# A change to a kernel

A Trainium2 kernel in raw Bass. Each change is traced through the code before it is run; then its result is given, and at the end why.

## The inputs

From the reference program:

~~~python
kernel_name = 'mk_flamingo_gated_d1_seqx_r4_5b9086'
~~~

The reference program's inputs, by name, type and shape:

~~~text
x: float32 [4, 512, 256]
ctx_1024: float32 [4, 512, 256]
g_xattn: float32 [1]
g_ffn: float32 [1]
L0_xattn_Wq: float32 [256, 256]
L0_xattn_bq: float32 [256]
L0_xattn_Wk: float32 [256, 256]
L0_xattn_bk: float32 [256]
L0_xattn_Wv: float32 [256, 256]
L0_xattn_bv: float32 [256]
L0_xattn_Wo: float32 [256, 256]
L0_xattn_bo: float32 [256]
L0_ffn_q_node_w: float32 [15, 256]
L0_ffn_q_node_b: float32 [15]
L0_ffn_q_w1: float32 [16, 256, 64]
L0_ffn_q_b1: float32 [16, 64]
L0_ffn_q_w2: float32 [16, 64, 256]
L0_ffn_q_b2: float32 [16, 256]
L0_ffn_k_node_w: float32 [15, 256]
L0_ffn_k_node_b: float32 [15]
L0_ffn_k_w1: float32 [16, 256, 64]
L0_ffn_k_b1: float32 [16, 64]
L0_ffn_k_w2: float32 [16, 64, 256]
L0_ffn_k_b2: float32 [16, 256]
L0_ffn_v_node_w: float32 [15, 256]
L0_ffn_v_node_b: float32 [15]
L0_ffn_v_w1: float32 [16, 256, 64]
L0_ffn_v_b1: float32 [16, 64]
L0_ffn_v_w2: float32 [16, 64, 256]
L0_ffn_v_b2: float32 [16, 256]
~~~

## The kernel

This version passes the check below. Parts that the changes do not touch are left out, as marked.

~~~python
import concourse.bass as bass
from concourse import mybir
from contextlib import ExitStack
F32 = mybir.dt.float32
BF16 = mybir.dt.bfloat16
I32 = mybir.dt.int32
ALU = mybir.AluOpType
ACT = mybir.ActivationFunctionType
AX = mybir.AxisListType
P = 128
B, S, D = 4, 512, 256
H, HD = 16, 16
TB = S // P
T = B * TB
KT = D // P
HG = 4
NG = H // HG
# ... lines 18 to 20 left out
LEAVES, HID, DEPTH = 16, 64, 4
NODES = LEAVES - 1
SETS = 3
SLOTS = T + LEAVES - 1
NT = SETS * SLOTS
PAIRS = (SLOTS + 1) // 2
NP = SETS * PAIRS
LOADS = T // 2
GXR = 4
YSR = 4
# ... lines 31 to 36 left out
WIDTH = [S - P * j for j in range(TB)]
START = [sum(WIDTH[:j]) for j in range(TB)]
SEEN = sum(WIDTH)
MAX_UNITS = [(0, [0, 1, 2, 3]), (1, [0, 1]), (1, [2, 3])] + [(i, [h]) for i in (2, 3) for h in range(HG)]
EXP_UNITS = [(j, [h]) for j in (0, 1) for h in range(HG)] + [(2, [0, 1]), (2, [2, 3]), (3, [0, 1, 2, 3])]
NU = len(MAX_UNITS)
# ... lines 43 to 50 stand in the diff
NORM_AT = 16
CT_AT, XT_AT, Q_AT, K_AT = 17, 19, 22, 24
V_AT, AOT_AT, O_AT = 7, 11, 13
LN_AT, X2T_AT, NODE_AT = [None, 27, 16, 16], 30, 34
X2T_LATE, NODE_LATE = 0, 2
LN_PER_UNIT = 2
MINUS_AT = [13 - LEAD + 11 * n for n in range(1, 5)]
def build(nc, x, ctxt, g_x, g_f, wq, bq, wk, bk, wv, bv, wo, bo, trees, out):
    xr = x.rearrange("b (t p) d -> b p t d", p=P)
# ... lines 60 to 66 stand in the diff
        def sb(name, shape, dt=F32):
            return stack.enter_context(nc.sbuf_tensor(name, shape, dt))
        def pb(name, shape, dt=F32):
            return stack.enter_context(nc.psum_tensor(name, shape, dt))
        def sem(name):
            return stack.enter_context(nc.semaphore(name))
        X = sb("X", [P, T, D])
        XS = sb("XS", [P, T, D])
        XT = sb("XT", [P, KT, S])
        CT = sb("CT", [P, KT, S])
        WQT = sb("WQT", [P, KT, D])
        WKT = sb("WKT", [P, KT, D])
        WVT = sb("WVT", [P, KT, D])
        WOT = sb("WOT", [P, KT, D])
        NODET = sb("NODET", [P, KT, SETS * NODES])
        B1T = sb("B1T", [2 * HID, SETS * LEAVES])
        Q32 = sb("Q32", [P, 4, S])
        PARTS = sb("PARTS", [P, 4, 3, S], BF16)
        QK = sb("QK", [P, 2, 2, H * S], BF16)
# ... lines 86 to 95 left out
        iota_row = sb("iota_row", [P, P])
        bias = sb("bias", [P, 2, KT])
        bvb = sb("bvb", [P, D])
        bob = sb("bob", [P, D])
# ... lines 100 to 106 left out
        y0 = sb("y0", [P, T])
        nt = sb("nt", [P, 2, T])
        MX = sb("MX", [P, 2, NG, TB, HG])
        MR = sb("MR", [P, 2, TB, HG])
        MP = sb("MP", [P, 2, TB, 3, HG], BF16)
# ... lines 112 to 117 stand in the diff
        pt1 = PT[:, 1, :, :].rearrange("p h s -> p (h s)")
        RAW = [pt0[:, KT * D * n:KT * D * (n + 1)].rearrange("p (a d) -> p a d", a=KT) for n in range(4)]
        RAWN = pt1[0:SETS * NODES, 0:D]
        RAWB1 = pt1[0:SETS * LEAVES, D:D + 2 * HID]
        AOT = AT[:, 0:KT, :]
        AO = AT[:, KT:2 * KT, :].rearrange("p c (t d) -> p (c t) d", d=D)
        W1 = QK[:, 0, :, :].rearrange("p a n -> p (a n)").bitcast(F32)[:, 0:SETS * LEAVES * 2 * HID]
        W2 = [QK[:, 1, 0, :].bitcast(F32), QK[:, 1, 1, :].bitcast(F32), pt0[:, 0:LEAVES * D]]
        used = [0]
        def carve(region, cols, dt=F32):
            words = cols * (2 if dt == BF16 else 4) // 4
            used[0] += words
            part = region[:, used[0] - words:used[0]]
            return part if dt == F32 else part.bitcast(dt)
        vaf = VA[:, :, :, :].rearrange("p a t c -> p (a t c)")
        atf = AT[:, :, :].rearrange("p g s -> p (g s)")
        def va(n, t):
            return VA[:, n, t, 0:H * VW].rearrange("p (h c) -> p h c", c=VW)
# ... lines 136 to 142 stand in the diff
        TOT = carve(vaf, SETS * LEAVES)
        CEND = carve(vaf, SETS * LEAVES)
        BEG = carve(vaf, SETS * LEAVES)
        POSF = carve(vaf, TS)
        ENDS = carve(vaf, SETS * LEAVES)
        LEAFOF = carve(vaf, TS)
        LEAFF = carve(vaf, SETS * SLOTS)
        assert used[0] <= vaf.shape[1] and SLOTS % 2
        used[0] = 0
        RK = carve(atf, TS * LEAVES)
        used[0] = 0
        GX = Q32[:, :, :].rearrange("p c s -> p (c s)").rearrange("p (n k d) -> p n k d", n=GXR, k=2)
        GXS = XT[:, :, :].rearrange("p k s -> p (k s)").rearrange("p (n k a c) -> p n k a c", n=2, k=2, a=2)
        GXT = carve(pt1, T * D)
        W1S = carve(pt1, 2 * 2 * 2 * HID).rearrange("p (n k d) -> p n k d", n=2, k=2)
        HT = carve(pt1, 2 * 2 * P).rearrange("p (n k d) -> p n k d", n=2, k=2)
# ... lines 159 to 161 left out
        LEQ = carve(partsf, SETS * SLOTS * LEAVES, BF16)
        POSY = carve(partsf, TS, I32)
        YS = carve(partsf, YSR * 2 * D).rearrange("p (n k d) -> p n k d", n=YSR, k=2)
        YQ = [region[:, 0:T // 2 * D].rearrange("p (t d) -> p t d", d=D) for region in (vaf, atf)]
        YV = QK[:, 1, 0, :].bitcast(F32).rearrange("p (t d) -> p t d", t=T)
        def y_rows(s, t):
            return (YQ[t // (T // 2)][:, t % (T // 2), :], XS[:, t, :], YV[:, t, :])[s]
# ... lines 169 to 175 left out
        ps_exp = pb("ps_exp", [P, EXP_BANKS, 512])
# ... lines 177 to 184 left out
        x_in = [sem(f"x_in{b}") for b in range(B)]
        c_in = [sem(f"c_in{b}") for b in range(B)]
        w_in = [sem(f"w_in{n}") for n in range(4)]
        small_in = sem("small_in")
        bias_in = sem("bias_in")
        node_in = sem("node_in")
        consts = sem("consts")
        ones_in = sem("ones_in")
        bob_ready = sem("bob_ready")
        xb_ready = sem("xb_ready")
        tanh_done = sem("tanh_done")
        bias_done = sem("bias_done")
        a_full, a_free = sem("a_full"), sem("a_free")
        d_full, d_free = sem("d_full"), sem("d_free")
        xn_ready = sem("xn_ready")
        chain_dve, chain_act, chain_pool = sem("chain_dve"), sem("chain_act"), sem("chain_pool")
        parts_ready = sem("parts_ready")
        parts_dve = sem("parts_dve")
        parts_out = [sem(f"parts_out{n}") for n in range(2)]
        first_out = [sem(f"first_out{n}") for n in range(2)]
        first_in = [sem(f"first_in{n}") for n in range(2)]
        qk_in = [sem(f"qk_in{n}") for n in range(2)]
        max_full, max_free = sem("max_full"), sem("max_free")
        mp_ready = sem("mp_ready")
        mt_in = [sem(f"mt_in{n}") for n in range(2)]
        exp_full, exp_free = sem("exp_full"), sem("exp_free")
# ... lines 211 to 221 stand in the diff
        y_out = [sem(f"y_out{n}") for n in range(YSR)]
        u_in = [[sem(f"u_in{s}{b}") for b in range(B)] for s in range(SETS)]
        ta_full, ta_free, td_full, td_free = (sem(n) for n in ("ta_full", "ta_free", "td_full", "td_free"))
        s_full, s_max, s_exp, p_full, p_free, o_full, out_ready = (
            sem(n) for n in ("s_full", "s_max", "s_exp", "p_full", "p_free", "o_full", "out_ready"))
# ... lines 227 to 235 left out
        for b in range(B):
            ahead = b + 2 if b + 2 < B else None
# ... lines 238 to 270 left out
            return scratch[bank_of[what]]
        def slots(p):
            first = SLOTS * (p // PAIRS) + 2 * (p % PAIRS)
            return [first] if p % PAIRS == PAIRS - 1 else [first, first + 1]
        def turned_at(u):
# ... lines 276 to 284 stand in the diff
        block = stack.enter_context(nc.Block())
        @block.sync
        def _(sp):
            sp.dma_start(X[:, 0:TB, :], xr[0]).then_inc(x_in[0], 16)
            sp.dma_start(CX[0], cr[0]).then_inc(c_in[0], 16)
            for n, w in enumerate((wq, wk, wv, wo)):
                sp.dma_start(RAW[n], w.rearrange("(a p) d -> p a d", p=P)).then_inc(w_in[n], 16)
                if n == 1:
                    sp.dma_start(X[:, TB:2 * TB, :], xr[1]).then_inc(x_in[1], 16)
            sp.dma_start(X[:, 2 * TB:3 * TB, :], xr[2]).then_inc(x_in[2], 16)
            sp.dma_start(X[:, 3 * TB:4 * TB, :], xr[3]).then_inc(x_in[3], 16)
            sp.wait_ge(consts, 3)
            for n in range(2):
                sp.dma_start(QK[ROWS:ROWS_MAX, n, 1, :].rearrange("p (a n) -> p a n", n=P),
                             onesb[0:ROWS_MAX - ROWS, :].unsqueeze(1).to_broadcast([ROWS_MAX - ROWS, H * S // P, P])
                             ).then_inc(ones_in, 16)
            def bounce_out(b):
                for c in range(4):
                    sp.wait_ge(parts_dve if c % 2 else parts_ready, parts_done(b, c))
                    sp.dma_start(parts_dram[b, c // 2, :, P * (c % 2):P * (c % 2 + 1), :].rearrange("n p s -> p n s"),
                                 PARTS[:, c, :, :]).then_inc(parts_out[c // 2] if b else first_out[c % 2], 16)
            def first_bounce_in():
                for m in range(2):
                    sp.wait_ge(first_out[m], 32)
# ... lines 309 to 314 left out
            def bounce_in(b):
                if b >= 2:
                    sp.wait_ge(exp_full, NU * NG * (b - 1))
                for s, used in enumerate((Q_PARTS, K_PARTS)):
                    sp.wait_ge(parts_out[s], 32 * b)
# ... lines 320 to 322 left out
            def load_ctx(b):
                sp.wait_ge(a_full, turn["ct", b - 1, 0] + 1)
                sp.wait_ge(d_full, turn["ct", b - 1, 1] + 1)
                if b == B - 1:
                    sp.wait_ge(parts_ready, parts_done(b - 1))
                    sp.wait_ge(parts_dve, parts_done(b - 1))
                sp.dma_start(CX[b], cr[b]).then_inc(c_in[b], 16)
# ... lines 330 to 335 left out
            for b in range(B):
# ... lines 337 to 339 left out
                    load_ctx(b + 3)
                if b + 2 < B:
                    bounce_in(b + 2)
                if b == B - 2:
                    sp.wait_ge(exp_full, NU * NG * (B - 1))
# ... lines 345 to 377 stand in the diff
            sp.wait_ge(out_done, 16 * T)
        @block.gpsimd
        def _(pool):
            links = 0
            def link(ins):
                nonlocal links
                links += 1
                ins.then_inc(chain_pool, 1)
                pool.wait_ge(chain_pool, links)
            made = 0
            def const(ins):
                nonlocal made
                made += 1
                ins.then_inc(consts, 1)
                pool.wait_ge(consts, made)
            link(nc.gpsimd.memset(ident[:, :], 0.0))
            link(nc.gpsimd.affine_select(out=ident[:, :], in_=ident[:, :], compare_op=ALU.not_equal, fill=1.0,
                                         base=0, pattern=[[-1, P]], channel_multiplier=1))
            const(nc.gpsimd.tensor_copy(identb[:, :], ident[:, :]))
            link(nc.gpsimd.memset(maskb[:, :], 0.0))
            const(nc.gpsimd.affine_select(out=maskb[:, :], in_=maskb[:, :], compare_op=ALU.is_ge, fill=MASKED,
                                          base=0, pattern=[[-1, P]], channel_multiplier=1))
            const(nc.gpsimd.memset(onesb[:, :], 1.0))
            link(nc.gpsimd.memset(maskt[:, :], 0.0))
            const(nc.gpsimd.affine_select(out=maskt[:, :], in_=maskt[:, :], compare_op=ALU.is_ge, fill=MASKED,
                                          base=0, pattern=[[1, P]], channel_multiplier=-1))
            for b in range(2):
                for t in range(TB):
                    nc.gpsimd.memset(va(b, t)[:, :, HD], 1.0)
# ... lines 407 to 412 stand in the diff
                pool.dma_start(dst, src).then_inc(small_in, 16)
            small(gates[:, 0:1], g_x.to_broadcast([P, 1]))
            small(gates[:, 1:2], g_f.to_broadcast([P, 1]))
            small(bvb[:, :], bv.rearrange("(a d) -> a d", a=1).to_broadcast([P, D]))
            for s in range(SETS):
                small(nbb[:, NODES * s:NODES * (s + 1)],
                      trees[s][1].rearrange("(a d) -> a d", a=1).to_broadcast([P, NODES]))
                pool.dma_start(RAWN[NODES * s:NODES * (s + 1), :], trees[s][0]).then_inc(node_in, 16)
                for k in range(2):
                    pool.dma_start(RAWB1[LEAVES * s:LEAVES * (s + 1), HID * k:HID * (k + 1)],
                                   trees[s][3]).then_inc(node_in, 16)
            small(bob[:, :], bo.rearrange("(a d) -> a d", a=1).to_broadcast([P, D]))
# ... lines 425 to 437 left out
            nc.gpsimd.tensor_scalar(bob[:, :], bob[:, :], tg[:, 0:1], None, ALU.mult).then_inc(bob_ready, 1)
            pool.wait_ge(bob_ready, 1)
            for b in range(B):
                pool.wait_ge(xn_ready, XN1_TURN(b))
                xb = X[:, TB * b:TB * (b + 1), :]
# ... lines 443 to 473 stand in the diff
                act.dma_start(bias[:, 0, :], bq.rearrange("(a p) -> p a", p=P)).then_inc(bias_in, 16)
                act.dma_start(bias[:, 1, :], bk.rearrange("(a p) -> p a", p=P)).then_inc(bias_in, 16)
            def evac(what, dst, src, func=ACT.Copy, **kw):
                act.wait_ge(a_full, turn[what] + 1)
                nc.scalar.activation(dst, src, func, **kw).then_inc(a_free, 1)
# ... lines 479 to 515 left out
            def evac_pv(b, hg):
                grp = NG * b + hg
                act.wait_ge(pv_done, TB * (grp + 1))
# ... lines 519 to 542 left out
            for b in range(B):
                for hg in range(NG):
                    grp = NG * b + hg
                    if grp >= 2:
                        act.wait_ge(pv_done, TB * (grp - 1))
                    for u, (j, heads) in enumerate(EXP_UNITS):
                        k = NU * grp + u
                        act.wait_ge(exp_full, k + 1)
# ... lines 551 to 581 left out
            act.wait_ge(leaf_ready, 1)
            for i in range(NP + 1):
                if i in turns:
                    u = turns[i]
                    s, n = divmod(u, LOADS)
                    act.wait_ge(xt_full, u + 1)
                    if s:
                        act.wait_ge(w1_ready, PAIRS * (s - 1) + LOADS + n + 1)
                    nc.scalar.activation(GXT[:, D * (T - 2 - 2 * n):D * (T - 2 * n)], ps_exp[:, u % 2, :], ACT.Copy
# ... lines 591 to 596 stand in the diff
                        act.wait_ge(y_full, r - 1)
                    for k, j in enumerate(slots(r)):
                        half = slice(HID * k, HID * (k + 1))
                        last = nc.scalar.activation(HT[0:HID, r % 2, k, :], ps_max[half, r % 2, 0:P], ACT.Relu,
                                                    bias=B1T[half, bass.ds(leaf[k] + LEAVES * (j // SLOTS), 1)])
                    last.then_inc(ht_free, 1)
            for n in range(T + 1):
                b = n // TB
                if n < T and n % TB == 0:
                    if b:
                        act.wait_ge(s_full, TB * b)
                    for s in range(2):
                        act.wait_ge(ta_full, 2 * b + s + 1)
                        nc.scalar.activation(YT[s][:, 0, :], ps_exp[:, 0, :], ACT.Copy).then_inc(ta_free, 1)
                if n < T:
# ... lines 612 to 614 left out
                    nc.scalar.activation(PR[:, n % 2, :], ps_max[:, n % 2, :], ACT.Exp, bias=negm[:, n % 2:n % 2 + 1],
                                         scale=D ** -0.5, accum_out=esum[:, n % 2:n % 2 + 1]).then_inc(s_exp, 1)
# ... lines 617 to 623 left out
        def _(pe):
            pe.wait_ge(consts, 2)
            def transposes(what, srcs, idn=ident, dt=F32):
                ps = claim(pe, what)
                ps = ps[:, :] if dt == F32 else ps[:, :].bitcast(dt)
                at = 0
# ... lines 630 to 637 left out
            def turn_x(b, halves=range(KT)):
                pe.wait_ge(xn_ready, XN1_TURN(b))
# ... lines 640 to 672 left out
            def max_unit(b, n):
# ... lines 674 to 683 left out
                for a, h in enumerate(heads):
                    nc.tensor.matmul(ps[:, a, :], q_of(b, HG * hg + h, ROWS, P * i, P * (i + 1)),
                                     k_of(b, HG * hg + h, ROWS, 0, w), start=(a == 0), stop=False,
                                     skip_group_check=True)
                nc.tensor.matmul(ps[:, :, P * i:w], identb[:, :], maskb[:, :].unsqueeze(1).to_broadcast([P, len(heads), P]),
                                 start=False, stop=True, skip_group_check=True).then_inc(max_full, 1)
            def exp_unit(b, n):
# ... lines 691 to 700 left out
                for a, h in enumerate(heads):
                    nc.tensor.matmul(ps_exp[:, k % EXP_BANKS, w * a:w * (a + 1)],
                                     k_of(b, HG * hg + h, ROWS_MAX, P * j, P * (j + 1)),
                                     q_of(b, HG * hg + h, ROWS_MAX, P * j, S), start=(a == 0), stop=False,
                                     skip_group_check=True)
                ps = ps_exp[:, k % EXP_BANKS, 0:w * len(heads)].rearrange("p (h s) -> p h s", h=len(heads))
                nc.tensor.matmul(ps[:, :, 0:P], identb[:, :], maskt[:, :].unsqueeze(1).to_broadcast([P, len(heads), P]),
                                 start=False, stop=True, skip_group_check=True).then_inc(exp_full, 1)
            def pv(b, hg, j):
# ... lines 710 to 721 left out
                last.then_inc(pv_done, 1)
# ... lines 723 to 749 left out
            def second_norm_pe(b):
                pe.wait_ge(xn_ready, XN2_TURN(b))
# ... lines 752 to 838 left out
            sel = LV[3].rearrange("p n k -> p (n k)")
            def rank(half):
                ps = ps_exp[:, half, 0:T // 2 * w]
                nc.tensor.matmul(ps, trib[:, :], sel[:, T // 2 * w * half:T // 2 * w * (half + 1)], start=True,
                                 stop=False, skip_group_check=True)
                lo = w if half == 0 else 0
                nc.tensor.matmul(ps[:, lo:T // 2 * w], onesb[:, :],
                                 CUM[:, T // 2 * w * half + lo - w:T // 2 * w * (half + 1) - w], start=False,
                                 stop=True, skip_group_check=True)
            pe.wait_ge(sel_ready, 1)
            pe.wait_ge(exp_free, NU * NG * B)
            rank(0)
            hold(18)
            second_norm_pe(B - 1)
            hold(2)
            node_scores_pe(B - 1)
            pe.wait_ge(sel_ready, 2)
# ... lines 856 to 861 stand in the diff
            for i in range(NP + 2):
                if i in turns:
                    u = turns[i]
                    pe.wait_ge(gx_in[u % GXR], 16 * (u // GXR + 1))
                    if u >= 2:
                        pe.wait_ge(xt_free, u - 1)
                    for k in range(2):
                        for a in range(2):
                            last = nc.tensor.matmul(ps_exp[:, u % 2, D * (1 - k) + P * a:D * (1 - k) + P * (a + 1)],
                                                    GX[:, u % GXR, k, a:D:2], ident[:, :], start=True, stop=True,
                                                    skip_group_check=True)
                    last.then_inc(xt_full, 1)
# ... lines 874 to 881 stand in the diff
                        pe.wait_ge(ht_free, r - 1)
                    for a in range(2):
                        for k in range(len(slots(r))):
                            last = nc.tensor.matmul(ps_max[HID * k:HID * (k + 1), r % 2, 0:P],
                                                    W1S[:, r % 2, k, HID * a:HID * (a + 1)], GXS[:, r % 2, k, a, :],
                                                    start=(a == 0), stop=(a == 1), skip_group_check=True)
                    last.then_inc(h_full, 1)
                r = i - 2
# ... lines 890 to 896 stand in the diff
                    for k, j in enumerate(slots(r)):
                        last = nc.tensor.matmul(ps_y(r)[:, D * k:D * (k + 1)], HT[:, r % 2, k, :],
                                                W2[j // SLOTS][:, bass.ds(leaf[r][k] * D, D)], start=True,
                                                stop=True, skip_group_check=True)
                    last.then_inc(y_full, 1)
                    del leaf[r]
            for n in range(T + 2):
                b = n // TB
                if n < T and n % TB == 0:
                    for s in range(2):
                        pe.wait_ge(u_in[s][b], 16 * TB)
                    for s in range(2):
                        for k in range(KT):
                            if 2 * b + s:
                                pe.wait_ge((ta_free, td_free)[k], 2 * b + s)
                            for t in range(TB):
                                last = nc.tensor.matmul(ps_exp[:, k, P * t:P * (t + 1)],
# ... lines 914 to 936 left out
                if 0 <= r < T:
                    if r % TB == 0:
                        pe.wait_ge(u_in[2][r // TB], 16 * TB)
# ... lines 940 to 947 left out
        def _(dve):
            links = 0
            def link(ins):
                nonlocal links
                links += 1
                ins.then_inc(chain_dve, 1)
                dve.wait_ge(chain_dve, links)
# ... lines 955 to 982 left out
            def second_norm(b, step):
                if step < LN_STEPS:
                    row_stats(TB * b, TB * (b + 1), step)
                elif step < LN_STEPS + TB:
                    ins = normed(TB * b + step - LN_STEPS)
                    if step == LN_STEPS + TB - 1:
                        ins.then_inc(xn_ready, 1)
            def norm_in(b):
# ... lines 991 to 995 left out
                last.then_inc(xn_ready, 1)
# ... lines 997 to 1002 left out
            def evac_parts(what, c, s):
                dve.wait_ge(d_full, turn[what] + 1)
                link(nc.vector.tensor_scalar(PARTS[:, c, 0, :], ps_d[:, :], bias[:, s, 1:2], None, ALU.add))
                nc.vector.scalar_tensor_tensor(out=Q32[:, c, :], in0=ps_d[:, :], scalar=bias[:, s, 1:2],
                                               in1=PARTS[:, c, 0, :], op0=ALU.add, op1=ALU.subtract).then_inc(d_free, 1)
# ... lines 1008 to 1024 left out
            def evac_v(b, halves=range(2)):
                if b >= 2:
                    dve.wait_ge(pv_done, TB * NG * (b - 1))
# ... lines 1028 to 1034 left out
            def take_max(b, n):
# ... lines 1036 to 1039 left out
                nc.vector.tensor_reduce(MX[:, b % 2, hg, i, heads[0]:heads[-1] + 1],
                                        ps_max[:, k % MAX_BANKS, 0:w * len(heads)].rearrange("p (h s) -> p h s", h=len(heads)),
                                        AX.X, ALU.max).then_inc(max_free, 1)
# ... lines 1043 to 1058 left out
            def normalise(b, hg):
# ... lines 1060 to 1065 left out
                nc.vector.tensor_tensor(
# ... lines 1067 to 1069 left out
                    ALU.mult).then_inc(d_free, 1)
            def evac_aot(b):
                evac(("aot", b, 1), copy(AOT[:, 1, :], ps_d[:, :]))
            def evac_back(b, halves=range(2)):
# ... lines 1074 to 1079 left out
                for u in halves:
# ... lines 1081 to 1083 left out
                    nc.vector.scalar_tensor_tensor(
                        out=pair, in0=ps[:, :].rearrange("p (a s) -> p a s", a=KT), scalar=tg[:, 0:1], in1=pair,
                        op0=ALU.mult, op1=ALU.add).then_inc(free, 1)
# ... lines 1087 to 1102 left out
            nc.vector.tensor_scalar(bias[:, 0, :], bias[:, 0, :], HD ** -0.5, None, ALU.mult).then_inc(bias_done, 1)
# ... lines 1104 to 1134 left out
            def route(first, last, step):
                lo, hi = SETS * first, SETS * last
# ... lines 1137 to 1155 left out
                elif step < ROUTE_STEPS + last - first:
                    t = first + step - ROUTE_STEPS
                    if t == 0:
                        ins = nc.vector.tensor_copy(CUM[:, 0:w], sel[:, 0:w])
                    else:
                        ins = nc.vector.tensor_tensor(CUM[:, w * t:w * (t + 1)], CUM[:, w * (t - 1):w * t],
                                                      sel[:, w * t:w * (t + 1)], ALU.add)
                    if t == last - 1:
                        ins.then_inc(sel_ready, 1)
                        if last < T:
                            dve.wait_ge(sel_ready, 1)
# ... lines 1167 to 1219 left out
            for step in range(1, LN_STEPS + TB):
                second_norm(B - 1, step)
            evac(("x2t", B - 1, 1), copy(XT[:, 1, :], ps_d[:, :]))
            evac_scores(B - 1)
            for step in range(ROUTE_STEPS + TB):
                route(T - TB, T, step)
            def fin_row(r):
                dve.wait_ge(o_full, r + 1)
                nc.vector.scalar_tensor_tensor(out=X[:, r, :], in0=ps_y(r)[:, 0:D], scalar=rd[:, r % 2, 1:2],
                                               in1=X[:, r, :], op0=ALU.mult, op1=ALU.add).then_inc(out_ready, 1)
            dve.wait_ge(rank_full, 1)
            link(nc.vector.tensor_copy(TOT, ps_exp[:, 2, 0:w]))
            for s in range(SETS):
                lo, hi = LEAVES * s, LEAVES * (s + 1)
                last = nc.vector.tensor_tensor_scan(CEND[:, lo:hi], ONE16, TOT[:, lo:hi], 0.0, ALU.mult, ALU.add)
# ... lines 1235 to 1243 stand in the diff
                    last = nc.vector.scalar_tensor_tensor(
                        out=rank4[:, at, lo:hi, :], in0=first.unsqueeze(1).to_broadcast([P, T // 2, hi - lo, LEAVES]),
# ... lines 1246 to 1278 stand in the diff
                                             max_val=min(LEAVES - 1, j % SLOTS)) for j in slots(i)]
            leaf = leaves_of(0)
            for i in range(NP + 2):
                if i < NP:
                    s, n = divmod(i, PAIRS)
                    if i >= 2:
                        dve.wait_ge(h_full, i - 1)
                    for k in range(len(slots(i))):
                        nc.vector.tensor_copy(W1S[:, i % 2, k, :],
                                              W1[:, bass.ds(leaf[k] * (2 * HID) + LEAVES * 2 * HID * s, 2 * HID)])
                    dve.wait_ge(xt_free, LOADS * s + min(n, LOADS - 1) + 1)
                    for k in range(len(slots(i))):
                        last = nc.vector.tensor_copy(
# ... lines 1292 to 1297 stand in the diff
                if r >= 0:
                    n = len(slots(r))
                    dve.wait_ge(y_full, r + 1)
                    if r >= YSR:
                        dve.wait_ge(y_out[r % YSR], 16 * (r // YSR))
                    nc.vector.tensor_copy(YS[:, r % YSR, 0:n, :].rearrange("p k d -> p (k d)"),
                                          ps_y(r)[:, 0:n * D]).then_inc(y_free, 1)
            for n in range(T + 2):
                b = n // TB
                if n < T and n % TB == 0:
                    if b:
                        dve.wait_ge(s_full, TB * b)
                    for s in range(2):
                        dve.wait_ge(td_full, 2 * b + s + 1)
                        nc.vector.tensor_copy(YT[s][:, 1, :], ps_exp[:, 1, :]).then_inc(td_free, 1)
                if n < T:
                    dve.wait_ge(s_full, n + 1)
                    link(nc.vector.tensor_reduce(m2[:, n % 2:n % 2 + 1], ps_max[:, n % 2, :], AX.X, ALU.max))
                    nc.vector.tensor_scalar(negm[:, n % 2:n % 2 + 1], m2[:, n % 2:n % 2 + 1], -(D ** -0.5), None,
                                            ALU.mult).then_inc(s_max, 1)
# ... lines 1318 to 1328 left out
def XN2_TURN(b):
    return [5, 6, 7, 8][b]
# ... lines 1331 to 1333 left out
def kernel(**inputs):
# ... lines 1335 to 1340 left out
    for name in _INS:
        a = _np.ascontiguousarray(inputs[name])
        arrays[f"in_{name}_dram"] = a
        args.append(nc.dram_tensor(f"in_{name}_dram", a.shape, _mybir.dt.from_np(a.dtype), kind="ExternalInput").ap())
    out = nc.dram_tensor("out_dram", (B, S, D), _mybir.dt.float32, kind="ExternalOutput").ap()
    trees = [args[12 + 6 * s:18 + 6 * s] for s in range(SETS)]
# ... lines 1347 to 1349 left out
~~~

## The check

Each version is built for the chip and then run in the instruction-level simulator with its race detector on. The run must end, and the outputs must be finite and agree with the reference within bounds. A version can fail by a data race, a semaphore race, a deadlock, NaN or inf, wrong values, a read of memory that it has not written, or a refusal by the build. The simulator fills memory that was never written with NaN and refuses most reads of bytes that still belong to an earlier tile.

## Change 1, to the kernel above

~~~diff
--- before.py
+++ after.py
@@ -43,8 +43,8 @@
 assert NU == len(EXP_UNITS)
 MAX_BANKS, EXP_BANKS = 2, 3
 PV_LAG = 3
-LOAD_LEAD = 3
 WARM = {0: 10, 1: 6}
+ROWS_AT = [8, 21]
 LEAD = 20
 LN_STEPS = 17
 ROUTE_STEPS = 9
@@ -60,7 +60,7 @@
     cr = ctxt.rearrange("b (t p) d -> b p t d", p=P)
     outr = out.rearrange("b (t p) d -> b p t d", p=P)
     parts_dram = nc.dram_tensor("parts_dram", (B, 2, 3, D, S), BF16, kind="Internal").ap()
-    xs_dram = [nc.dram_tensor(f"xs_dram{s}", (B * S, D), F32, kind="Internal").ap() for s in range(SETS)]
+    xs_dram = nc.dram_tensor("xs_dram", (B * S, D), F32, kind="Internal").ap()
     ys_dram = [nc.dram_tensor(f"ys_dram{s}", (SLOTS * P, D), F32, kind="Internal").ap() for s in range(SETS)]
     stack = ExitStack()
     with stack:
@@ -112,6 +112,16 @@
         MT = sb("MT", [3 * HG, 2, S], BF16)
         SC = sb("SC", [P, T, SETS * NODES])
         POSI = sb("POSI", [P, T * SETS], I32)
+        DIGIT = sb("DIGIT", [P, T * SETS], I32)
+        LOW = sb("LOW", [P, T * SETS])
+        SEL = sb("SEL", [P, T * SETS, LEAVES], BF16)
+        IS_LOW = CT[:, :, :].rearrange("p k s -> p (k s)").bitcast(BF16).rearrange("p (t n) -> p t n", n=P)
+        wkf = WKT[:, :, :].rearrange("p k d -> p (k d)").bitcast(BF16)
+        IS_TILE = wkf[:, 0:T * T].rearrange("p (t n) -> p t n", n=T)
+        ID = wkf[:, T * T:3 * T * T].rearrange("p (t a n) -> p t a n", a=2, n=T)
+        ROW = sb("ROW", [P, SETS, T], I32)
+        lane = sb("lane", [P, 1])
+        LANE = sb("LANE", [P, T])
         LEAFI = MX[:, :, :, :, :].rearrange("p n g t h -> p (n g t h)").bitcast(I32)[:, 0:NT]
         CX = [XS[:, TB * (B - 1):TB * B, :]] * (B - 1) + [Q32[:, 0:2, :].rearrange("p c (t d) -> p (c t) d", d=D)]
         pt0 = PT[:, 0, :, :].rearrange("p h s -> p (h s)")
@@ -136,7 +146,7 @@
         TS = T * SETS
         q32f = Q32[:, :, :].rearrange("p c s -> p (c s)")
         GO = carve(q32f, TS * NODES, BF16).rearrange("p (n k) -> p n k", k=NODES)
-        LV = [carve(q32f, TS * 2 ** d, BF16).rearrange("p (n k) -> p n k", k=2 ** d) for d in (1, 2, 3, 4)]
+        LV = [carve(q32f, TS * 2 ** d, BF16).rearrange("p (n k) -> p n k", k=2 ** d) for d in (1, 2, 3)] + [SEL[:, :, :]]
         CUM = carve(q32f, TS * LEAVES, BF16)
         used[0] = 0
         ONE16 = carve(vaf, LEAVES)
@@ -211,11 +221,12 @@
         pv_done = sem("pv_done")
         ot_ready = sem("ot_ready")
         out_done = sem("out_done")
-        xs_out = [sem(f"xs_out{s}") for s in range(SETS)]
+        xs_out = sem("xs_out")
         w1_in = sem("w1_in")
         w2_in = [sem(f"w2_in{n}") for n in range(SETS)]
-        sel_ready, rank_full, pos_ready, leaf_ready, pos_y_ready = (
-            sem(n) for n in ("sel_ready", "rank_full", "pos_ready", "leaf_ready", "pos_y_ready"))
+        sel_ready, rank_full, id_ready, row_full, row_ready, leaf_ready, pos_y_ready = (
+            sem(n) for n in ("sel_ready", "rank_full", "id_ready", "row_full", "row_ready", "leaf_ready",
+                             "pos_y_ready"))
         gx_in = [sem(f"gx_in{n}") for n in range(GXR)]
         xt_full, xt_free, h_full, w1_ready, ht_free, y_full, y_free = (
             sem(n) for n in ("xt_full", "xt_free", "h_full", "w1_ready", "ht_free", "y_full", "y_free"))
@@ -276,9 +287,6 @@
             s, n = divmod(u, LOADS)
             return n if s == 0 else PAIRS * (s - 1) + LOADS + 5 + n
         turns = {turned_at(u): u for u in range(SETS * LOADS)}
-        loads = {}
-        for u in range(SETS * LOADS):
-            loads.setdefault(max(0, turned_at(u) - LOAD_LEAD), []).append(u)
         def rows(p):
             first = 2 * P * (p % PAIRS)
             return slice(first, first + P * len(slots(p)))
@@ -345,33 +353,35 @@
                     for s in range(SETS):
                         sp.dma_start(W1[:, LEAVES * 2 * HID * s:LEAVES * 2 * HID * (s + 1)].rearrange("p (l n) -> p l n", l=LEAVES),
                                      trees[s][2].rearrange("l (p j) h -> p l (j h)", j=2)).then_inc(w1_in, 16)
-            for s in range(SETS):
-                if s == 0:
-                    sp.wait_ge(exp_full, NU * NG * B)
-                if s == 2:
-                    sp.wait_ge(pv_done, TB * NG * B)
-                sp.dma_start(W2[s][0:HID, :].rearrange("p (l d) -> p l d", l=LEAVES),
-                             trees[s][4].rearrange("l h d -> h l d")).then_inc(w2_in[s], 16)
-                sp.dma_start(W2[s][HID + 1:P, :].rearrange("p (l d) -> p l d", l=LEAVES),
-                             trees[s][4][:, 1:HID, :].rearrange("l h d -> h l d")).then_inc(w2_in[s], 16)
+            def store_normed(b):
+                sp.wait_ge(xn_ready, XN2_TURN(b))
+                sp.dma_start(xs_dram[S * b:S * (b + 1), :].rearrange("(t p) d -> p t d", p=P),
+                             XS[:, TB * b:TB * (b + 1), :]).then_inc(xs_out, 16)
+            def w2_leaves(s, lo, hi):
+                cols = slice(D * lo, D * hi)
+                sp.dma_start(W2[s][0:HID, cols].rearrange("p (l d) -> p l d", d=D),
+                             trees[s][4][lo:hi].rearrange("l h d -> h l d")).then_inc(w2_in[s], 16)
+                sp.dma_start(W2[s][HID + 1:P, cols].rearrange("p (l d) -> p l d", d=D),
+                             trees[s][4][lo:hi, 1:HID, :].rearrange("l h d -> h l d")).then_inc(w2_in[s], 16)
+            def w2_bias(s):
                 sp.dma_start(W2[s][HID:HID + 1, :], trees[s][5].rearrange("(a l) d -> a (l d)", a=1)).then_inc(w2_in[s], 16)
-            for i in range(NP + GXR + 1):
-                for u in loads.get(i, []):
-                    s, n = divmod(u, LOADS)
-                    if u == 0:
-                        sp.wait_ge(pos_y_ready, 1)
-                    sp.wait_ge(xs_out[s], 16 * T)
-                    if u >= GXR:
-                        sp.wait_ge(xt_full, u - GXR + 1)
-                    sp.dma_start(GX[:, u % GXR, :, :],
-                                 xs_dram[s][2 * P * n:2 * P * (n + 1), :].rearrange("(k p) d -> p k d", p=P)
-                                 ).then_inc(gx_in[u % GXR], 16)
-                r = i - GXR - 1
-                if r >= 0:
-                    n = len(slots(r))
-                    sp.wait_ge(y_free, r + 1)
-                    sp.dma_start(ys_dram[r // PAIRS][rows(r), :].rearrange("(k p) d -> p k d", p=P),
-                                 YS[:, r % YSR, 0:n, :]).then_inc(y_out[r % YSR], 16)
+            for b in range(B - 1):
+                store_normed(b)
+            sp.wait_ge(exp_full, NU * NG * B)
+            w2_bias(0)
+            w2_leaves(0, 0, LEAVES)
+            store_normed(B - 1)
+            w2_bias(1)
+            w2_leaves(1, 0, LEAVES)
+            sp.wait_ge(pv_done, TB * NG * B)
+            w2_bias(2)
+            for r in range(NP):
+                n = len(slots(r))
+                sp.wait_ge(y_free, r + 1)
+                sp.dma_start(ys_dram[r // PAIRS][rows(r), :].rearrange("(k p) d -> p k d", p=P),
+                             YS[:, r % YSR, 0:n, :]).then_inc(y_out[r % YSR], 16)
+                if r < LEAVES:
+                    w2_leaves(2, r, r + 1)
             for n in range(T):
                 sp.wait_ge(out_ready, n + 1)
                 sp.dma_start(outr[n // TB, :, n % TB, :], X[:, n, :]).then_inc(out_done, 16)
@@ -407,6 +417,8 @@
                 link(nc.gpsimd.memset(VA[:, b, :, H * VW:VROW], 0.0))
             link(nc.gpsimd.affine_select(out=trib[:, :], in_=onesb[:, :], compare_op=ALU.is_gt, fill=0.0,
                                     base=0, pattern=[[1, P]], channel_multiplier=-1))
+            link(nc.gpsimd.iota(lane[:, :], pattern=[[0, 1]], base=0, channel_multiplier=1,
+                                allow_small_or_imprecise_dtypes=True))
             const(nc.gpsimd.iota(iota_row[:, :], pattern=[[1, P]], base=0, channel_multiplier=0,
                            allow_small_or_imprecise_dtypes=True))
             def small(dst, src):
@@ -443,31 +455,43 @@
                 nc.gpsimd.tensor_tensor(xb, xb, bob[:, :].unsqueeze(1).to_broadcast([P, TB, D]), ALU.add).then_inc(xb_ready, 1)
                 if b + 2 < B:
                     split(b + 2)
-            pool.wait_ge(xn_ready, XN2_TURN(B - 1))
-            for s in range(SETS):
-                pool.wait_ge(pos_ready, 1 if s == 0 else 2)
+            def gather_x(u):
+                s, n = divmod(u, LOADS)
+                if n == 0:
+                    pool.wait_ge(row_ready, s + 1)
+                if u >= GXR:
+                    pool.wait_ge(xt_full, u - GXR + 1)
+                for k in range(2):
+                    nc.gpsimd.indirect_dma_start(
+                        out=GX[:, u % GXR, k, :], out_offset=None, in_=xs_dram[:, :],
+                        in_offset=bass.IndirectOffsetOnAxis(ap=ROW[:, s, 2 * n + k:2 * n + k + 1], axis=0)).then_inc(
+                            gx_in[u % GXR], 16)
+            def gather_y(s, t):
+                c = t * SETS + s
+                if t == 0:
+                    if s == 0:
+                        pool.wait_ge(pos_y_ready, 1)
+                    for n in range(YSR):
+                        pool.wait_ge(y_out[n], 16 * len(range(n, PAIRS * (s + 1), YSR)))
+                if s < SETS - 1:
+                    pool.wait_ge(y_full, min(PAIRS * (s + 1) + 4 + t, NP - 1))
+                nc.gpsimd.indirect_dma_start(
+                    out=y_rows(s, t), out_offset=None, in_=ys_dram[s][:, :],
+                    in_offset=bass.IndirectOffsetOnAxis(ap=POSY[:, c:c + 1], axis=0)).then_inc(
+                        u_in[s][t // TB], 16)
+            pool.wait_ge(xs_out, 16 * B)
+            for u in range(2 * LOADS):
+                gather_x(u)
+            for t in range(2):
+                gather_y(0, t)
+            for n in range(LOADS):
+                gather_x(2 * LOADS + n)
+                gather_y(0, 2 + n)
+            for t in range(2 + LOADS, T):
+                gather_y(0, t)
+            for s in range(1, SETS):
                 for t in range(T):
-                    c = t * SETS + s
-                    if s:
-                        ahead = t // 2 - 2 if s == 1 else 10 + 3 * t // 4
-                        if ahead > 0:
-                            pool.wait_ge(h_full, ahead)
-                    nc.gpsimd.indirect_dma_start(
-                        out=xs_dram[s][:, :], out_offset=bass.IndirectOffsetOnAxis(ap=POSI[:, c:c + 1], axis=0),
-                        in_=XS[:, t, :], in_offset=None).then_inc(xs_out[s], 16)
-            for s in range(SETS):
-                if s == 0:
-                    pool.wait_ge(pos_y_ready, 1)
-                for n in range(YSR):
-                    pool.wait_ge(y_out[n], 16 * len(range(n, PAIRS * (s + 1), YSR)))
-                for t in range(T):
-                    c = t * SETS + s
-                    if s < SETS - 1:
-                        pool.wait_ge(y_full, min(PAIRS * (s + 1) + 4 + t, NP - 1))
-                    nc.gpsimd.indirect_dma_start(
-                        out=y_rows(s, t), out_offset=None, in_=ys_dram[s][:, :],
-                        in_offset=bass.IndirectOffsetOnAxis(ap=POSY[:, c:c + 1], axis=0)).then_inc(
-                            u_in[s][t // TB], 16)
+                    gather_y(s, t)
         @block.scalar
         def _(act):
             with nc.allow_non_contiguous_dma(reason="three vectors of 256 elements"):
@@ -591,6 +615,8 @@
                                          ).then_inc(xt_free, 1)
                 r = i - 1
                 if r >= 0:
+                    if r == PAIRS:
+                        act.wait_ge(leaf_ready, SETS)
                     leaf = [nc.scalar.value_load(LEAFI[0:1, j:j + 1], min_val=0, max_val=LEAVES - 1) for j in slots(r)]
                     act.wait_ge(h_full, r + 1)
                     if r >= 2:
@@ -856,6 +882,14 @@
             rank(1)
             nc.tensor.matmul(ps_exp[:, 2, 0:w], onesb[:, :], CUM[:, w * (T - 1):w * T], start=True,
                              stop=True).then_inc(rank_full, 1)
+            def row_numbers(s):
+                pe.wait_ge(id_ready, s + 1)
+                for t in range(T):
+                    last = nc.tensor.matmul(ps_exp[:, 2, 64:64 + 2 * T], IS_LOW[:, t, :],
+                                            ID[:, t, :, :].rearrange("p a n -> p (a n)"), start=(t == 0),
+                                            stop=(t == T - 1), skip_group_check=True)
+                last.then_inc(row_full, 1)
+            row_numbers(0)
             pe.wait_ge(w1_in, 48)
             pe.wait_ge(leaf_ready, 1)
             leaf = {}
@@ -874,8 +908,12 @@
                 for _ in range(WARM.get(i, 0)):
                     nc.tensor.matmul(ps_pv[:, :], identb[:, :], onesb[:, :].unsqueeze(1).to_broadcast([P, TB, P]),
                                      start=True, stop=True)
+                if i in ROWS_AT:
+                    row_numbers(ROWS_AT.index(i) + 1)
                 r = i - 1
                 if 0 <= r < NP:
+                    if r == PAIRS:
+                        pe.wait_ge(leaf_ready, SETS)
                     leaf[r] = [nc.tensor.value_load(LEAFI[0:1, j:j + 1], min_val=0, max_val=LEAVES - 1) for j in slots(r)]
                     pe.wait_ge(w1_ready, r + 1)
                     if r >= 2:
@@ -890,7 +928,7 @@
                 if 0 <= r < NP:
                     for s in range(SETS):
                         if SLOTS * s in slots(r):
-                            pe.wait_ge(w2_in[s], 48)
+                            pe.wait_ge(w2_in[s], 16 * (2 * LEAVES + 1 if s == 2 else 3))
                     pe.wait_ge(ht_free, r + 1)
                     if r >= 2:
                         pe.wait_ge(y_free, r - 1)
@@ -1235,9 +1273,10 @@
             link(last)
             link(nc.vector.tensor_tensor(BEG, CEND, TOT, ALU.subtract))
             rank4 = RK.rearrange("p (t s k) -> p t s k", t=T, s=SETS)
-            sel4 = LV[3].rearrange("p (t s) k -> p t s k", s=SETS)
-            posf, posi = (v.rearrange("p (t s) -> p t s", s=SETS) for v in (POSF, POSI[:, :]))
-            for lo, hi in ((0, 1), (1, SETS)):
+            sel4 = SEL[:, :, :].rearrange("p (t s) k -> p t s k", s=SETS)
+            posf, posi, digit, low = (v.rearrange("p (t s) -> p t s", s=SETS)
+                                      for v in (POSF, POSI[:, :], DIGIT[:, :], LOW[:, :]))
+            def add_first(lo, hi):
                 first = BEG.rearrange("p (s k) -> p s k", s=SETS)[:, lo:hi, :]
                 for half in range(2):
                     at = slice(T // 2 * half, T // 2 * (half + 1))
@@ -1246,33 +1285,92 @@
                         scalar=1.0, op0=ALU.mult, op1=ALU.add,
                         in1=ps_exp[:, half, 0:T // 2 * w].rearrange("p (t s k) -> p t s k", t=T // 2, s=SETS)[:, :, lo:hi, :])
                 link(last)
-                link(nc.vector.tensor_tensor(rank4[:, :, lo:hi, :], rank4[:, :, lo:hi, :], sel4[:, :, lo:hi, :], ALU.mult))
-                link(nc.vector.tensor_reduce(posf[:, :, lo:hi], rank4[:, :, lo:hi, :], AX.X, ALU.add))
-                nc.vector.tensor_copy(posi[:, :, lo:hi], posf[:, :, lo:hi]).then_inc(pos_ready, 1)
+            def position(lo, hi, step):
+                if step == 0:
+                    link(nc.vector.tensor_tensor(rank4[:, :, lo:hi, :], rank4[:, :, lo:hi, :], sel4[:, :, lo:hi, :],
+                                                 ALU.mult))
+                elif step == 1:
+                    link(nc.vector.tensor_reduce(posf[:, :, lo:hi], rank4[:, :, lo:hi, :], AX.X, ALU.add))
+                elif step == 2:
+                    link(nc.vector.tensor_copy(posi[:, :, lo:hi], posf[:, :, lo:hi]))
+                    link(nc.vector.tensor_scalar(digit[:, :, lo:hi], posi[:, :, lo:hi], 7, None, ALU.arith_shift_right))
+                    link(nc.vector.scalar_tensor_tensor(out=low[:, :, lo:hi], in0=digit[:, :, lo:hi], scalar=-float(P),
+                                                        in1=posf[:, :, lo:hi], op0=ALU.mult, op1=ALU.add))
+            def one_hot(s, step):
+                tile_row = iota_row[:, 0:T].unsqueeze(1).to_broadcast([P, T, T])
+                if step == 0:
+                    link(nc.vector.tensor_tensor(IS_TILE[:, :, :], digit[:, :, s].unsqueeze(2).to_broadcast([P, T, T]),
+                                                 tile_row, ALU.is_equal))
+                    nc.vector.tensor_scalar(ID[:, :, 0, :], IS_TILE[:, :, :], lane[:, 0:1], None, ALU.mult)
+                    link(nc.vector.scalar_tensor_tensor(
+                        out=ID[:, :, 1, :], in0=iota_row[:, 0:T].unsqueeze(2).to_broadcast([P, T, T]), scalar=float(P),
+                        in1=IS_TILE[:, :, :], op0=ALU.mult, op1=ALU.mult))
+                else:
+                    at = slice(T // 4 * (step - 1), T // 4 * step)
+                    ins = nc.vector.tensor_tensor(
+                        IS_LOW[:, at, :], low[:, at, s].unsqueeze(2).to_broadcast([P, T // 4, P]),
+                        iota_row[:, :].unsqueeze(1).to_broadcast([P, T // 4, P]), ALU.is_equal)
+                    if step == 4:
+                        ins.then_inc(id_ready, 1)
+            def row_list(s):
+                dve.wait_ge(row_full, s + 1)
+                link(nc.vector.tensor_copy(LANE[:, :], ps_exp[:, 2, 64:64 + T]))
+                nc.vector.scalar_tensor_tensor(out=ROW[:, s, :], in0=ps_exp[:, 2, 64 + T:64 + 2 * T], scalar=1.0,
+                                               in1=LANE[:, :], op0=ALU.mult, op1=ALU.add).then_inc(row_ready, 1)
             leaf_row = iota_row[:, 0:LEAVES]
+            leq = LEQ.rearrange("p (s n k) -> p s n k", s=SETS, n=SLOTS)
+            def leaf_list(s, step):
+                at = slice(SLOTS * s, SLOTS * (s + 1))
+                if step == 0:
+                    link(nc.vector.tensor_tensor(
+                        leq[:, s], ENDS[:, LEAVES * s:LEAVES * (s + 1)].unsqueeze(1).to_broadcast([P, SLOTS, LEAVES]),
+                        iota_row[:, 0:SLOTS].unsqueeze(2).to_broadcast([P, SLOTS, LEAVES]), ALU.is_le))
+                elif step == 1:
+                    link(nc.vector.tensor_reduce(LEAFF[:, at], leq[:, s], AX.X, ALU.add))
+                else:
+                    nc.vector.scalar_tensor_tensor(out=LEAFI[:, at], in0=iota_row[:, 0:SLOTS], scalar=1.0 - T,
+                                                   in1=LEAFF[:, at], op0=ALU.add, op1=ALU.max).then_inc(leaf_ready, 1)
+                    dve.wait_ge(leaf_ready, s + 1)
+            def slot_positions(step):
+                if step == 0:
+                    link(nc.vector.tensor_tensor(RK.rearrange("p (n k) -> p n k", k=LEAVES), SEL[:, :, :],
+                                                 leaf_row.unsqueeze(1).to_broadcast([P, TS, LEAVES]), ALU.mult))
+                elif step == 1:
+                    link(nc.vector.tensor_reduce(LEAFOF, RK.rearrange("p (n k) -> p n k", k=LEAVES), AX.X, ALU.add))
+                else:
+                    nc.vector.scalar_tensor_tensor(out=POSY, in0=LEAFOF, scalar=float(P), in1=POSF, op0=ALU.mult,
+                                                   op1=ALU.add).then_inc(pos_y_ready, 1)
+            def lists(i):
+                if i < 3:
+                    position(1, SETS, i)
+                elif i < 8:
+                    one_hot(1, i - 3)
+                elif i == 9:
+                    row_list(1)
+                elif 10 <= i < 13:
+                    leaf_list(1, i - 10)
+                    leaf_list(2, i - 10)
+                elif 13 <= i < 16:
+                    slot_positions(i - 13)
+                elif 16 <= i < 21:
+                    one_hot(2, i - 16)
+                elif i == 22:
+                    row_list(2)
+            add_first(0, 1)
+            for step in range(3):
+                position(0, 1, step)
+            for step in range(5):
+                one_hot(0, step)
+            add_first(1, SETS)
             link(nc.vector.tensor_scalar(LEAFOF[:, 0:LEAVES], leaf_row, 1.0 / P, None, ALU.add))
             for s in range(SETS):
                 lo, hi = LEAVES * s, LEAVES * (s + 1)
                 last = nc.vector.scalar_tensor_tensor(out=ENDS[:, lo:hi], in0=CEND[:, lo:hi], scalar=1.0 / P,
                                                       in1=LEAFOF[:, 0:LEAVES], op0=ALU.mult, op1=ALU.add)
             link(last)
-            leq = LEQ.rearrange("p (s n k) -> p s n k", s=SETS, n=SLOTS)
-            for s in range(SETS):
-                last = nc.vector.tensor_tensor(
-                    leq[:, s], ENDS[:, LEAVES * s:LEAVES * (s + 1)].unsqueeze(1).to_broadcast([P, SLOTS, LEAVES]),
-                    iota_row[:, 0:SLOTS].unsqueeze(2).to_broadcast([P, SLOTS, LEAVES]), ALU.is_le)
-            link(last)
-            link(nc.vector.tensor_reduce(LEAFF, LEQ.rearrange("p (n k) -> p n k", k=LEAVES), AX.X, ALU.add))
-            nc.vector.scalar_tensor_tensor(
-                out=LEAFI.rearrange("p (s n) -> p s n", s=SETS),
-                in0=iota_row[:, 0:SLOTS].unsqueeze(1).to_broadcast([P, SETS, SLOTS]), scalar=1.0 - T,
-                in1=LEAFF.rearrange("p (s n) -> p s n", s=SETS), op0=ALU.add, op1=ALU.max).then_inc(leaf_ready, 1)
-            link(nc.vector.tensor_tensor(RK.rearrange("p (n k) -> p n k", k=LEAVES), LV[3],
-                                         leaf_row.unsqueeze(1).to_broadcast([P, TS, LEAVES]), ALU.mult))
-            link(nc.vector.tensor_reduce(LEAFOF, RK.rearrange("p (n k) -> p n k", k=LEAVES), AX.X, ALU.add))
-            nc.vector.scalar_tensor_tensor(out=POSY, in0=LEAFOF, scalar=float(P), in1=POSF, op0=ALU.mult,
-                                           op1=ALU.add).then_inc(pos_y_ready, 1)
-            dve.wait_ge(leaf_ready, 1)
+            row_list(0)
+            for step in range(3):
+                leaf_list(0, step)
             dve.wait_ge(w1_in, 48)
             def leaves_of(i):
                 return [nc.vector.value_load(LEAFI[0:1, j:j + 1], min_val=max(0, j % SLOTS - T + 1),
@@ -1292,6 +1390,7 @@
                             GXS[:, i % 2, k, :, :].rearrange("p a c -> p (a c)"),
                             GXT[:, bass.ds(leaf[k] * D + D * (T - 1 - 2 * n - k), D)])
                     last.then_inc(w1_ready, 1)
+                    lists(i)
                     if i + 1 < NP:
                         leaf = leaves_of(i + 1)
                 r = i - 2
~~~

### Trace

1. Inventory, in diff order.
 - Constants: LOAD_LEAD goes; ROWS_AT = [8, 21] comes.
 - `xs_dram`: three tensors become one.
 - New SBUF: DIGIT, LOW, SEL, ROW, lane, LANE; IS_LOW overlays CT, IS_TILE and ID overlay WKT.
 - LV[3] moves from Q32 to SEL, so CUM moves down in Q32.
 - Semaphores: xs_out becomes one; pos_ready goes; id_ready, row_full, row_ready come.
 - SP: the `loads` table and the GX loads go; `store_normed` comes; W2[2] is loaded leaf by leaf.
 - Pool: an iota into lane; scatters become `gather_x` into GX; `gather_y` is interleaved.
 - ACT and PE: a `leaf_ready` wait at r == PAIRS.
 - PE: `row_numbers` into ps_exp bank 2; w2_in[2] threshold 16 * 33.
 - DVE: position, one-hot and leaf work split into `lists(i)`.

2. Sizes. T=16, SLOTS=31, PAIRS=16, NP=48, LOADS=8. New tensors add 192+192+1536+192+4+64 = 2180 bytes per partition, small growth. CT holds 2*512 fp32 = 2048 bf16, exactly 16*128 for IS_LOW. WKT holds 1024 bf16; IS_TILE takes 256 and ID 512. In Q32, GO 360 + LV 48+96+192 + CUM 384 = 1080 of 2048 words. All fit.

3. Do the overlays overwrite live data? CT and WKT are operands of batch projections. DVE writes IS_LOW and IS_TILE after `dve.wait_ge(rank_full, 1)`, posted by a PE matmul that follows them; the Trainium skill's TensorE page says matmuls complete in program order. GX overlays CUM, GO and LV; `gather_x(0)` waits row_ready 1, which DVE posts after rank_full and after its route work. SEL has its own bytes, so the later `slot_positions` still reads it intact. Closed.

4. Is the row algebra right? IS_LOW[p,t,m] is low == m; ID[...,0,n] is lane where digit == n; ID[...,1,n] is 128*t there. Summing over p and t gives p in columns 64..79 and 128t in 80..95. Values up to 127 and multiples of 128 up to 1920 are exact in bf16. ROW = sum of both, one source row for position 128n+m, and the stored order is `(t p)`, row 128t+p. The row_list op has one PSUM input and one SBUF input, legal on VectorE.

5. PSUM. `row_numbers` writes bank 2, columns 64..95. TOT at columns 0..47 was copied out with a link before id_ready. Row_list reads follow row_full, and id_ready for the next set follows that read on DVE. The xt matmuls use banks 0 and 1; PE reaches them after leaf_ready 1, which follows the linked `add_first(1, SETS)`. The definition of `ps_y` lies in omitted lines, so nothing rests on it here.

6. W2[2] and the stores. Waits exp_full and pv_done stay before W2[0] and W2[2]. Leaves r=0..15 go after y_free 1..16; PE needs them at pair 32 and waits 16*33 = 528, the total of 16*2+1 DMAs. xs_out is awaited only at 64, the total of four stores. y_rows(1, t) reuses XS after that wait. Closed.

7. Can the slot machinery hang? xt turns fall at i=0..7, 13..20 and 29..36. `row_numbers(1)` at PE i=8 needs lists(7), which needs xt_free 8 from ACT i=7, which follows PE i=7. `row_numbers(2)` at i=21 needs lists(20), which needs xt_free 13 from ACT i=17, which follows PE i=17. `gather_x(16)` needs row_ready 3 from DVE i=22, and gather_y before it needs y_full 21 from PE i=22; its consumer is PE i=29. `gather_x(20)` needs xt_full 17 from PE i=29; its consumer is i=33. No cycle appears.

8. Does gather_y overwrite vaf or atf scratch? It waits pos_y_ready (DVE i=15) and all set 0 y_out counts. Leaf lists for sets 1 and 2 end at i=12. One_hot(2) at 16..20 uses DIGIT, LOW, lane and iota_row, none in those regions. Leaf_ready reaches 3 at i=12, before leaves_of(16) at i=15. Closed.

9. GX handshake. The writer was one SP DMA per u:
 `sp.dma_start(GX[:, u % GXR, :, :], ...).then_inc(gx_in[u % GXR], 16)`.
 Now the loop `for k in range(2):` issues two gathers, each ending in `gx_in[u % GXR], 16`. The slot therefore gains 32 per u. Does the reader follow? The PE line
 `pe.wait_ge(gx_in[u % GXR], 16 * (u // GXR + 1))`
 stands between the hunks at 856 and 874 and is in neither.
 - u=0: waits 16, while the two gathers give 32. Sixteen can come from k=0 alone, or from a mixture of engine completions of both gathers.
 - u=4: waits 32, already reached when both u=0 gathers finished, before u=4's own gathers count.
 - u=23 (slot 3): waits 96; slot 3's six uses give 192 in total, so 96 is reached after u=11.

10. Does another line order the second gather before the matmuls? PE earlier waits leaf_ready 1, w1_in, and xt_free u-1; none is posted by a gather. Row_ready orders only the gathers' start. Pool itself waits xt_full u-3 before reusing a slot, which protects the old readers, not the new data. The matmul loop reads `GX[:, u % GXR, k, a:D:2]` for both k. The Trainium skill's DMA page warns that with two DMAs in flight on one semaphore an intermediate count says nothing about which bytes have landed, and that two DMAs on one queue are not ordered in completion. Nothing closes this.

11. The effect has two faces. The wait at 16 can be met by either gather's increments, and the remaining increments are unordered with the wait: a semaphore race. The read of GX k=1 is also unordered with its DMA write, a data race following from the same wait. For u=4 onward the matmul may also take stale rows, which would be wrong values if the detector let the run continue.

12. Weighing. Spaces, overlays, PSUM reuse, W2 thresholds and slot order hold on the printed lines. The fault is the count of gx_in: the writers doubled and the waiting threshold did not, from u=0 on, on every schedule. The ambiguous semaphore wait at u=0 precedes the GX read it was to protect, so a semaphore race is expected to be reported first, with a data race on GX the nearest alternative.

Verdict before the run: it fails with a semaphore race (chance of passing: 4 in 100).

### Result

The version failed with a semaphore race.

~~~text
SemaphoreRace: PE (I-5425) waits for semaphore $161 gx_in0 >= 16, which can be met by Pool (I-489) (incremented it to 16) and also by Pool (I-492) (incremented it to 32): on hardware the wait may pass after either.
~~~

## Trying a fix

Step 9 found this fault. The message's PE wait on gx_in0 >= 16 is the u=0 wait; Pool I-489 and I-492 are the k=0 and k=1 gathers of `gather_x(0)`, raising the semaphore to 16 and 32. The PE threshold must count 32 for each use of a slot.

~~~diff
--- before.py
+++ after.py
@@ -897,5 +897,5 @@
                 if i in turns:
                     u = turns[i]
-                    pe.wait_ge(gx_in[u % GXR], 16 * (u // GXR + 1))
+                    pe.wait_ge(gx_in[u % GXR], 32 * (u // GXR + 1))
                     if u >= 2:
                         pe.wait_ge(xt_free, u - 1)
~~~

At u the slot has been used u // GXR + 1 times, so the new threshold equals every increment issued so far, up to 192 for each slot. The next use waits for xt_full of the matmuls that follow this wait, so no later increment can meet it early. The threshold is reachable, as both gathers precede it. The remaining risk is a fault hidden behind this one, in the overlays, the gathered rows or the order of the interleaved queues. Chance of passing: 77 in 100.

The patched version passed the check.

The pass confirms that 32 per use is the count PE has to ask for, and no fault showed behind the first; the patched version was not run on a chip. The patch cures the fault: the wait now covers both gathers of its use and no more. It gives up no part of the change, and the printed lines show no other wait on `gx_in` to mend.

## Why change 1 failed

The deciding rule, which the message applies and which follows from the Trainium skill's DMA page: a count that several DMAs in flight share proves landing only at their full total. Before the change a single SP DMA filled both k of a slot with one increment of 16, so the same wait asked for the whole slot. A chip would be harmed too, since PE could read rows that have not landed.

The trace in hindsight. Steps 9 and 10 decided it, and both hold: the count per use against the wait, and the search for another line that orders the second gather. The message confirms the u=0 case. The stale rows from u=4 on and the data race on `GX`, named in step 11, were not shown by a run; the patched version waits for 64 at u=4 and for 32 more at each later use of the slot, so it has neither. Its pass also agrees with steps 2 to 8 on overlays, `W2` thresholds and slot order in the simulator. Step 5 left the definition of `ps_y` open because its lines are left out.

To carry over. When one DMA per buffer slot is replaced by several that increment the same semaphore, recount the total per use and compare it with every wait on that semaphore, including waits in lines the diff does not touch.
